# A change to a kernel

A Trainium2 kernel in raw Bass. Each change is traced through the code before it is run; then its result is given, and at the end why.

## The inputs

From the reference program:

~~~python
kernel_name = 'mk_decoder_preln_d2_seqx_r8_105e98'
~~~

The reference program's inputs, by name, type and shape:

~~~text
x: float32 [16, 128, 256]
ctx_1024: float32 [16, 128, 128]
mask_BxS2_bf1: bool [16, 128]
L0_attn_Wqkv: float32 [768, 256]
L0_attn_Wout: float32 [256, 256]
L0_xattn_Wq: float32 [256, 2048]
L0_xattn_Wk: float32 [128, 2048]
L0_xattn_Wv: float32 [128, 2048]
L0_xattn_Wo: float32 [2048, 256]
L0_xattn_gq: float32 [128]
L0_xattn_gk: float32 [128]
L0_ffn_router_weight: float32 [8, 256]
L0_ffn_sh_gate: float32 [1024, 256]
L0_ffn_sh_up: float32 [1024, 256]
L0_ffn_sh_down: float32 [256, 1024]
L0_ffn_r_gate: float32 [128, 256]
L0_ffn_r_up: float32 [128, 256]
L0_ffn_r_down: float32 [256, 128]
L1_attn_Wq: float32 [256, 256]
L1_attn_bq: float32 [256]
L1_attn_Wk: float32 [256, 64]
L1_attn_bk: float32 [64]
L1_attn_Wv: float32 [256, 64]
L1_attn_bv: float32 [64]
L1_attn_Wo: float32 [256, 256]
L1_attn_bo: float32 [256]
L1_xattn_Wq: float32 [256, 2048]
L1_xattn_Wk: float32 [128, 1024]
L1_xattn_Wv: float32 [128, 1024]
L1_xattn_Wo: float32 [2048, 256]
L1_ffn_gate_w: float32 [1024, 256]
L1_ffn_up_w: float32 [1024, 256]
L1_ffn_down_w: float32 [256, 1024]
~~~

## The kernel

This version passes the check below. Parts that the changes do not touch are left out, as marked.

~~~python
import numpy as np
import concourse.bass as bass
from concourse import mybir
from contextlib import ExitStack
F32 = mybir.dt.float32
BF16 = mybir.dt.bfloat16
F32R = mybir.dt.float32r
I32 = mybir.dt.int32
HIGH_BITS = -(1 << 12)
ALU = mybir.AluOpType
ACT = mybir.ActivationFunctionType
AX = mybir.AxisListType
P = 128
BATCHES = 16
PARTS = ((0, 0), (0, 1), (1, 0))
EMBED = 256
# ... lines 17 to 19 left out
def nonneg(count):
    return max(count, 0) if isinstance(count, int) else count
class Chain:
    def __init__(self, engine, sem, per):
        self.engine, self.sem, self.per = engine, sem, per
# ... lines 25 to 42 left out
class Core:
    def __init__(self, nc, ctx):
# ... lines 45 to 61 left out
        self.region = [ctx.enter_context(nc.sbuf_tensor("weights_even", [P, 10240], F32)), None]
        self.banks = [ctx.enter_context(nc.psum_tensor(f"bank{n}", [P, 512], F32)) for n in range(8)]
# ... lines 64 to 71 left out
class Layer:
# ... lines 73 to 86 left out
    def sbuf(self, name, shape, dtype=F32):
        return self.ctx.enter_context(self.nc.sbuf_tensor(f"{self.name}_{name}", shape, dtype))
    def sem(self, name):
        self.used += 1
        return self.core.semaphores[self.parity][self.used - 1]
    def clear_last_layers_semaphores(self, sp):
        last = [s.num for s in self.core.semaphores[1 - self.parity]]
# ... lines 94 to 99 left out
    def dve_normalise(self, dve, b):
        dve.wait_ge(self.hT_filled, nonneg(b))
        dve.tensor_scalar(self.h[:, :], self.core.batch_x(b), self.core.column(self.core.mean, b),
                          self.core.column(self.core.rstd, b), ALU.subtract, ALU.mult)\
# ... lines 104 to 127 left out
class Statistics:
# ... lines 129 to 134 left out
    def dve(self, dve, first, k=1):
        core, columns = self.core, slice(first, first + self.batches)
        for j in range(self.batches):
            last = dve.bn_stats(self.stats[:, j, :], core.batch_x(first + j))
# ... lines 139 to 147 left out
    def pool_rstd(self, pool, first, k=1):
        core, columns = self.core, slice(first, first + self.batches)
# ... lines 150 to 191 left out
def load_weights(sp, core, n, dram, places=None, parts=2):
    columns = dram.shape[1]
    for k in range(parts):
        a, e = columns * k // parts, columns * (k + 1) // parts
        place = places[k] if places else core.region[n % 2][:, a:e]
        sp.dma_start(place[:, 0:e - a], dram[:, a:e], max_dma_last_dim=8192)\
# ... lines 198 to 201 left out
def left_to_next(b):
    return isinstance(b, int) and b >= LEFT_BY_ONE
def batch_there(b):
    return not isinstance(b, int) or 0 <= b < BATCHES
def causal_attention(nc, core, dram, weights, next_weights, high_weights, low_weights):
# ... lines 207 to 214 left out
    with ExitStack() as ctx:
        layer = Layer(core, n, "causal", ctx)
        sem, sbuf = layer.sem, layer.sbuf
        region = core.region[n]
        at = 0
        def place(columns, pattern=None, **sizes):
# ... lines 221 to 225 left out
        wqk = place(EC * 2 * EMBED, "p (c n) -> p c n", c=EC)
        wv, wo = (place(EC * EMBED, "p (c n) -> p c n", c=EC) for k in range(2))
# ... lines 228 to 233 left out
        qk_cos, qk_sin, qk = (place(2 * EMBED) for k in range(3))
        hT = [layer.hT, place(EC * P, "p (c t) -> p c t", c=EC)]
        qT_bf = [sbuf(f"qT_bf{s}", [P, EC, P], BF16) for s in range(2)]
        kT_bf = [sbuf(f"kT_bf{s}", [P, EC, 2, P], BF16) for s in range(2)]
        q_own = [place(EC * 2 * P, "p (c h t) -> p c h t", c=EC, h=2) for s in range(2)]
        kT = [place(EC * P, "p (c t) -> p c t", c=EC) for s in range(2)]
        values = [sbuf(f"values{s}", [P, HEADS, TILE]) for s in range(2)]
        maxima = [sbuf(f"maxima{s}", [P, SLOTS, PER], BF16) for s in range(2)]
        probs = place(SLOTS * PER * P, "p (g x) -> p g x", g=SLOTS)
        outT = place(PER * P, "p (m q) -> p m q", m=PER)
# ... lines 244 to 248 left out
        high_slice = [place(SLICE) for s in range(2)]
# ... lines 250 to 265 left out
        def chunk_at_end_of(t):
            return t + 3 if isinstance(t, int) and t + 3 in range(1, CHUNKS) else None
        def begins(b):
            return isinstance(b, int) and b < 2
# ... lines 270 to 285 left out
        def _(pool):
# ... lines 287 to 294 left out
            def mask_maxima(b, s, pair):
                for j in range(2):
# ... lines 297 to 300 left out
                    with nc.allow_low_precision("the maximum only shifts a softmax's exponents"):
                        pool.tensor_tensor(masked_maxima[g][:, :, :],
                                           maxima[s][:, g, :].unsqueeze(2).to_broadcast([P, PER, P]),
                                           later.unsqueeze(1).to_broadcast([P, PER, P]), ALU.subtract)\
                            .then_inc(maxima_masked, 1)
            def split_weights(b, s):
                part = slice_of(to_split, b)
                pool.wait_ge(weights_high, b + 1)
                pool.tensor_tensor(slice_of(low_weights, b), part, high_slice[s][:, :], ALU.subtract)\
                    .then_inc(weights_low, 1)
                pool.wait_ge(weights_low, b + 1)
                pool.tensor_tensor(slice_of(high_weights, b), part, slice_of(low_weights, b).bitcast(F32),
                                   ALU.subtract).then_inc(weights_split, 1)
# ... lines 314 to 402 left out
        def _(dve):
# ... lines 404 to 446 left out
            def take_high(b, s):
                if isinstance(b, int) and b == 0:
# ... lines 449 to 452 left out
            def step(t, s):
# ... lines 454 to 473 left out
                if isinstance(t, int) and t == 1:
# ... lines 475 to 477 left out
        def _(pe):
# ... lines 479 to 481 left out
            def scores(b, s, pair):
                if pair == 0:
                    if isinstance(b, int) and b == 0:
# ... lines 485 to 625 left out
def pool_round(pool, scratch, out, step, done):
    step(pool.tensor_tensor(scratch.scaled[:, :], scratch.scaled[:, :], scratch.rounder[:, :], ALU.add))
    step(pool.tensor_tensor(scratch.scaled[:, :], scratch.scaled[:, :], scratch.rounder[:, :], ALU.subtract))
# ... lines 629 to 636 left out
def there(i):
    return not isinstance(i, int) or 0 <= i < TOTAL_GROUPS
# ... lines 639 to 650 left out
def normed_cross_attention(nc, core, dram, next_weights, high_weights, low_weights):
# ... lines 652 to 656 left out
    with ExitStack() as ctx:
        layer = Layer(core, n, "cross1", ctx)
        sem, sbuf = layer.sem, layer.sbuf
# ... lines 660 to 666 left out
        probsT = [sbuf(f"{half}_probsT", [P, PER, P], F32R) for half in ("high", "low")]
        heads = [[sbuf(f"{half}_heads{x}", [P, PER, P], F32R) for half in ("high", "low")] for x in range(2)]
        wo_split = [sbuf(f"{half}_wo", [P, HEADS, EMBED], F32R) for half in ("high", "low")]
        context = [sbuf(f"context{s}", [P, P]) for s in range(2)]
        context_halves = [[sbuf(f"{half}_context{s}", [P, P], F32R) for half in ("high", "low")] for s in range(2)]
        high = [sbuf(f"high{s}", [P, EC + 1, P], F32R) for s in range(2)]
        low = [sbuf(f"low{s}", [P, EC + 1, P], F32R) for s in range(2)]
# ... lines 674 to 681 left out
        bank_q, bank_k, bank_qT, bank_kT, bank_scores, bank_probsT, bank_out, bank_y = core.banks
# ... lines 683 to 702 left out
        def fused_weights(k, half):
            return wo_split[half][:, 2 * k:2 * k + 2, :].rearrange("p h n -> p (h n)")
        def loads(b, s):
            return 16 * ((b - s) // 2 + 1) if isinstance(b, int) else (b - s) * 8 + 16
# ... lines 707 to 721 left out
        def _(pool):
# ... lines 723 to 745 left out
            def low_context(b, s):
                pool.wait_ge(context_high, b + 1)
                pool.tensor_tensor(context_halves[s][1][:, :], context[s][:, :],
                                   context_halves[s][0][:, :].bitcast(F32), ALU.subtract).then_inc(context_low, 1)
            def step(t, s):
                for g in range(GROUPS):
# ... lines 752 to 762 left out
                    if isinstance(i, int) and i == -1:
# ... lines 764 to 766 left out
        def _(act):
# ... lines 768 to 770 left out
            def copy_high(b, s):
# ... lines 772 to 774 left out
                act.activation(high[s][:, :, :], bank_kT[:, 0:EMBED + P].rearrange("p (c t) -> p c t", t=P),
# ... lines 776 to 840 left out
        def _(dve):
            def fused_lows(k):
                dve.wait_ge(fused_high, k + 1)
                dve.tensor_tensor(fused_weights(k, 1), fused_banks[k][:, :], fused_weights(k, 0).bitcast(F32),
                                  ALU.subtract).then_inc(fused_low, 1)
# ... lines 846 to 867 left out
            def make_low_heads(i, x):
                dve.wait_ge(heads_high, i + 1)
                dve.tensor_tensor(heads[x][1][:, :, :], four(bank_out), heads[x][0][:, :, :].bitcast(F32),
                                  ALU.subtract).then_inc(heads_low, 1)
            def make_low_probsT(i):
                dve.wait_ge(probsT_high, i + 1)
                dve.tensor_tensor(probsT[1][:, :, :], four(bank_probsT), probsT[0][:, :, :].bitcast(F32), ALU.subtract)\
# ... lines 875 to 883 left out
            def make_low(b, s):
                dve.wait_ge(high_ready, b + 1)
                dve.tensor_tensor(low[s][:, :, :], bank_kT[:, 0:EMBED + P].rearrange("p (c t) -> p c t", t=P),
                                  high[s][:, :, :].bitcast(F32), ALU.subtract).then_inc(halves_ready, 1)
# ... lines 888 to 892 left out
            def update_x(b):
                dve.wait_ge(added, GROUPS * (b + 1))
                dve.tensor_tensor(core.batch_x(b), core.batch_x(b), bank_y[:, 0:EMBED], ALU.add)\
# ... lines 896 to 900 left out
            def step(t, s):
                for g in range(GROUPS):
# ... lines 903 to 929 left out
                    if isinstance(i, int) and i == -1:
# ... lines 931 to 933 left out
        def _(pe):
# ... lines 935 to 954 left out
            def add_halves(out, s, chunks, first_column, g):
                jobs = [(c, a, b) for c in chunks for a, b in PARTS]
                for k, (c, a, b) in enumerate(jobs):
                    at = first_column + c % EC * HEADS * D + g * PER * D
                    half = (high, low)[a][s]
                    last = pe.matmul(out, half[:, c, :], split_weights[b][:, at:at + PER * D],
# ... lines 961 to 1000 left out
            def weigh_context(i, b, s, g):
# ... lines 1002 to 1005 left out
                for m, (a, c) in enumerate(PARTS):
                    last = pe.matmul(bank_out[:, :], context_halves[s][a][:, :],
                                     probsT[c][:, :, :].rearrange("p h q -> p (h q)"),
                                     start=(m == 0), stop=(m == len(PARTS) - 1))
                last.then_inc(out_filled, 1)
            def add_output(i, x, b, s, g):
# ... lines 1012 to 1014 left out
                jobs = [(g * PER + j, j, a, c) for j in range(PER) for a, c in PARTS]
                for m, (h, j, a, c) in enumerate(jobs):
                    last = pe.matmul(bank_y[:, 0:EMBED], heads[x][a][:, j, :], wo_split[c][:, h, :],
# ... lines 1018 to 1047 left out
def pair_there(p):
    return not isinstance(p, int) or 0 <= p < PAIRS
# ... lines 1050 to 1052 left out
INTER = 1024
GATE_UP_JOBS, TURNED_EARLY = 2 * EC * INTER // 512, 4
def gate_up_job(k):
    return k % (2 * EC) // EC, k % EC, k // (2 * EC)
def job_source(weights, k, i):
    w, c, half = gate_up_job(k)
    at = w * EC * INTER + (4 * half + i) * EMBED + c * P
    return weights[:, at:at + P]
def job_target(split, k):
    w, c, half = gate_up_job(k)
    at = w * EC * INTER + c * INTER + half * 512
    return split[:, at:at + 512]
def masked_cross_attention(nc, core, dram, next_weights, quantised_h, split):
# ... lines 1066 to 1076 left out
    with ExitStack() as ctx:
        layer = Layer(core, n, "cross4", ctx)
        sem, sbuf = layer.sem, layer.sbuf
# ... lines 1080 to 1091 left out
        wo_split = [sbuf(f"{half}_wo", [P, HEADS, EMBED], F32R) for half in ("high", "low")]
        areas = [region[:, k * JOBS * P:(k + 1) * JOBS * P] for k in range(6)]
        qT, probs, probsT = ([four(a) for a in areas[2 * k:2 * k + 2]] for k in range(3))
        heads = [[sbuf(f"{half}_heads{x}", [P, JOBS, P], F32R) for half in ("high", "low")] for x in range(2)]
        hT = [[sbuf(f"{half}_hT{s}", [P, EC, BOTH, P], F32R) for half in ("high", "low")] for s in range(2)]
# ... lines 1097 to 1123 left out
        bank_probsT, bank_out, bank_y = core.banks[4], core.banks[5], core.banks[6:8]
# ... lines 1125 to 1145 left out
        def fused_weights(k, half):
            if k < FUSED_QK:
                c, g = k // HEADS_PER_BANK, k % HEADS_PER_BANK
                return wqk_split[half][:, c, g * 512:(g + 1) * 512]
            h = (k - FUSED_QK) * 2
            return wo_split[half][:, h:h + 2, :].rearrange("p h n -> p (h n)")
        def pair_ahead(p):
            return pair_there(p) and (not isinstance(p, int) or BOTH * p < QUANTISED_AHEAD)
        def loads(p, s):
            return 16 * ((p - s) // 2 + 1) if isinstance(p, int) else (p - s) * 8 + 16
# ... lines 1156 to 1175 left out
        def _(pool):
# ... lines 1177 to 1186 left out
            def round_h(q, part):
# ... lines 1188 to 1192 left out
                elif part == 1:
                    pool.wait_ge(h_round_chain, base + 1)
                    pool.tensor_tensor(scaled[:, :], scaled[:, :], rounder[:, :], ALU.subtract)\
# ... lines 1196 to 1313 left out
        def _(dve):
# ... lines 1315 to 1317 left out
            dve.tensor_scalar(key_bias[:, :], core.mask[:, :], 1.0, -NEG, ALU.subtract, ALU.mult)\
# ... lines 1319 to 1359 left out
            def make_low_hT(b, s, k):
                dve.wait_ge(high_ready, b + 1)
                dve.tensor_tensor(hT[s][1][:, :, k, :], bank_h[:, 0:EMBED].rearrange("p (c t) -> p c t", c=EC),
                                  hT[s][0][:, :, k, :].bitcast(F32), ALU.subtract).then_inc(low_ready, 1)
            for k in range(FUSED):
                dve.wait_ge(fused_high, k + 1)
                dve.tensor_tensor(fused_weights(k, 1), core.banks[FUSED_BANKS[k]][:, :],
                                  fused_weights(k, 0).bitcast(F32), ALU.subtract).then_inc(fused_low, 1)
                if k in TURNED_AFTER:
                    make_low_hT(TURNED_AFTER.index(k), 0, TURNED_AFTER.index(k))
            def make_low_heads(i, x):
                dve.wait_ge(heads_high, i + 1)
                dve.tensor_tensor(heads[x][1][:, :, :], four(bank_out), heads[x][0][:, :, :].bitcast(F32),
                                  ALU.subtract).then_inc(heads_low, 1)
# ... lines 1374 to 1385 left out
            def scale_slice(b, k):
                if isinstance(b, int) and b == 0:
# ... lines 1388 to 1391 left out
            def update_x(b, p, s, k):
                dve.wait_ge(added, GROUPS * (p + 1))
                dve.tensor_tensor(core.batch_x(b), core.batch_x(b), bank_y[s][:, k * EMBED:(k + 1) * EMBED],
# ... lines 1395 to 1399 left out
            def make_low_late_weights():
                for k in range(TURNED_EARLY):
                    dve.wait_ge(turned_high, k + 1)
                    dve.tensor_tensor(job_target(split[1], k), core.banks[k][:, :], job_target(split[0], k).bitcast(F32),
                                      ALU.subtract).then_inc(turned_low, 1)
# ... lines 1405 to 1447 left out
        def _(pe):
# ... lines 1449 to 1479 left out
            def project_q(i, p, s, g):
# ... lines 1481 to 1485 left out
                jobs = [(c, a, b) for c in range(EC) for a, b in PARTS]
# ... lines 1487 to 1524 left out
            def add_output(i, x, p, s, g):
# ... lines 1526 to 1528 left out
                jobs = [(k, j, a, b) for k in range(BOTH) for j in range(PER) for a, b in PARTS]
                for m, (k, j, a, b) in enumerate(jobs):
                    last = pe.matmul(bank_y[s][:, k * EMBED:(k + 1) * EMBED], heads[x][a][:, k * PER + j, :],
# ... lines 1532 to 1567 left out
def gated_mlp(nc, core, dram, next_weights):
    n = 2
    INTER, EXPERTS = 1024, 8
    TILES = INTER // P + 1
    QUAD = 4
    QUADS = BATCHES // QUAD
    LAST = TILES - 1
    PER_TILE = 2 * EC * P + EMBED
    ROUTER_AT = TILES * PER_TILE
    COLUMNS = ROUTER_AT + EC * EXPERTS
    STRIP = 32
    with ExitStack() as ctx:
        layer = Layer(core, n, "mlp", ctx)
        sem, sbuf = layer.sem, layer.sbuf
        region = core.region[n % 2]
        split_weights = [sbuf(f"{name}_weights", [P, ROUTER_AT], F32R) for name in ("high", "low")]
# ... lines 1584 to 1587 left out
        hT = [sbuf(f"{name}_hT", [P, EC, QUAD * P], F32R) for name in ("high", "low")]
# ... lines 1589 to 1591 left out
        halves = [[sbuf(f"{name}_inner{s}", [P, QUAD * P], F32R) for name in ("high", "low")] for s in range(2)]
# ... lines 1593 to 1596 left out
        bank_h, bank_y = core.banks[0:2], core.banks[6:8]
# ... lines 1598 to 1615 left out
        def downs(i):
            q, k = divmod(i, TILES)
# ... lines 1618 to 1625 left out
        def _(pool):
            def low_inner(i):
                pool.wait_ge(inner_high, i + 1)
                pool.wait_ge(tile_down, downs(i - 2))
                pool.tensor_tensor(halves[i % 2][1][:, :], inner[i % 2][:, :],
                                   halves[i % 2][0][:, :].bitcast(F32), ALU.subtract).then_inc(inner_low, 1)
# ... lines 1632 to 1637 left out
            for q in range(QUADS):
                for k in range(TILES):
                    low_inner(TILES * q + k)
# ... lines 1641 to 1645 left out
        def _(act):
# ... lines 1647 to 1652 left out
            def high_h(q):
                for c in range(EC):
                    act.wait_ge(layer.hT_filled, EC * q + c + 1)
                    act.wait_ge(tile_filled, TILES * q)
# ... lines 1657 to 1675 left out
            for q in range(QUADS):
                for k in range(TILES):
                    i = TILES * q + k
# ... lines 1679 to 1685 left out
                    if q == 0 and k + 2 < TILES:
# ... lines 1687 to 1689 left out
            high_inner(TILES * QUADS - 1)
        @block.vector
        def _(dve):
            share_step = Chain(dve, share_chain, 3)
            tail_step = Chain(dve, layer.tail_chain, STATISTICS_STEPS)
            def low_weights(k):
                dve.wait_ge(weights_high, k + 1)
                dve.tensor_tensor(of_tile(split_weights[1], k), of_tile(region, k),
                                  of_tile(split_weights[0], k).bitcast(F32), ALU.subtract).then_inc(weights_low, 1)
            def normalise(q, j):
# ... lines 1700 to 1703 left out
                dve.tensor_scalar(h[:, j, :], core.batch_x(b), core.column(core.mean, b), core.column(core.rstd, b),
                                  ALU.subtract, ALU.mult).then_inc(layer.h_ready, 1)
            def low_h(q):
                for c in range(EC):
                    dve.wait_ge(high_ready, EC * q + c + 1)
                    dve.tensor_tensor(hT[1][:, c, :], bank_h[c][:, :], hT[0][:, c, :].bitcast(F32), ALU.subtract)\
# ... lines 1710 to 1720 left out
            def best_two(q):
# ... lines 1722 to 1728 left out
                dve.tensor_tensor(gap[:, :].unsqueeze(2), top[:, :, 1:2], top[:, :, 0:1], ALU.subtract)\
# ... lines 1730 to 1738 left out
            def add_routed(q):
                dve.wait_ge(tile_down, downs(TILES * q))
# ... lines 1741 to 1744 left out
            def update_x(q):
                for j in range(QUAD):
                    dve.wait_ge(tile_down, DOWN_STEPS * q + LAST + j // 2 * 2 + 2)
                    dve.wait_ge(routed_added, QUAD * q + j + 1)
                    dve.scalar_tensor_tensor(core.batch_x(QUAD * q + j), y_of(bank_y, j), 0.5, x_routed[:, j, :],
# ... lines 1750 to 1769 left out
            dve.tensor_tensor(router_side(1), router, router_side(0).bitcast(F32), ALU.subtract)
# ... lines 1771 to 1773 left out
            for q in range(QUADS):
                for k in range(TILES):
                    gate(TILES * q + k)
# ... lines 1777 to 1792 left out
                    if q == 0 and k + 2 < TILES:
# ... lines 1794 to 1798 left out
        def _(pe):
# ... lines 1800 to 1807 left out
            def route_strips(q):
# ... lines 1809 to 1812 left out
                jobs = [(half, c) for half in range(2) for c in range(EC)]
                for m, (half, c) in enumerate(jobs):
                    last = pe.matmul(bank_h[0][0:STRIP, :], router_sides[:, c, :], hT[half][:, c, :],
# ... lines 1816 to 1825 left out
            def gate_and_up(i, k):
                if i < TILES:
                    pe.wait_ge(weights_low, k + 1)
                pe.wait_ge(inner_ready, nonneg(i - 1))
                jobs = [(c, a, b) for c in range(EC) for a, b in PARTS]
# ... lines 1831 to 1836 left out
            def down(q, k):
                i = TILES * q + k
                at = k * PER_TILE + 2 * EC * P
                pe.wait_ge(inner_low, i + 1)
                if k == 0:
                    pe.wait_ge(top_ready, q + 1)
                if k == 1:
                    pe.wait_ge(layer.x_updated, QUAD * q)
                for j in range(QUAD):
                    for m, (a, b) in enumerate(PARTS):
                        if k == 0:
                            start, stop = m == 0, m == len(PARTS) - 1
                        else:
                            start, stop = k == 1 and m == 0 and j % 2 == 0, k == LAST and m == len(PARTS) - 1
                        last = pe.matmul(y_of(bank_h if k == 0 else bank_y, j),
                                         halves[i % 2][a][:, j * P:(j + 1) * P], split_weights[b][:, at:at + EMBED],
                                         start=start, stop=stop, skip_group_check=(k > 0))
                    if k == LAST or j == QUAD - 1:
                        last.then_inc(tile_down, 1)
            turn_h(0)
            for q in range(QUADS):
                route_strips(q)
                for k in range(TILES):
                    gate_and_up(TILES * q + k, k)
                    if k == 0:
                        add_strips(q)
                    if q > 0 and k == 0:
                        down(q - 1, LAST)
                    if k >= 2 and k < LAST:
                        down(q, k - 2)
                if q + 1 < QUADS:
                    turn_h(q + 1)
                down(q, LAST - 2)
                down(q, LAST - 1)
            down(QUADS - 1, LAST)
def grouped_attention(nc, core, dram, next_weights):
# ... lines 1873 to 1881 left out
    with ExitStack() as ctx:
        layer = Layer(core, n, "grouped", ctx)
        sem, sbuf = layer.sem, layer.sbuf
# ... lines 1885 to 1925 left out
        def values_of(s, first, width):
            tiles = values[s].rearrange("p (i x) -> p i x", i=EC)[:, :, 0:P]
            return tiles.rearrange("p i (j e) -> p i j e", e=TILE)[:, :, :, first:first + width]
# ... lines 1929 to 1941 left out
        def _(pool):
# ... lines 1943 to 1968 left out
            def step(t, s):
# ... lines 1970 to 1978 left out
                if isinstance(t, int) and t == -1:
# ... lines 1980 to 1982 left out
        def _(act):
# ... lines 1984 to 2045 left out
            def step(t, s):
# ... lines 2047 to 2049 left out
                if batch_there(t + 2) and not (isinstance(t, int) and t == -2):
# ... lines 2051 to 2066 left out
                if isinstance(t, int) and t == -2:
# ... lines 2068 to 2076 left out
                if isinstance(t, int) and t == 1:
# ... lines 2078 to 2080 left out
        def _(dve):
            heads_step = Chain(dve, heads_chain, 1)
            tail_step = Chain(dve, layer.tail_chain, STATISTICS_STEPS)
            def row_maxima(b, s, c, pair):
                dve.wait_ge(scores_filled, GROUPS * b + SLOTS * c + 2 * pair + 2)
                if isinstance(b, int) and b == 0 and c == 0 and pair == 0:
# ... lines 2087 to 2126 left out
            def step(t, s):
# ... lines 2128 to 2143 left out
                if isinstance(t, int) and t == -1:
                    left.dve(dve, LEFT_BY_QUAD)
                if isinstance(t, int) and t == 1:
# ... lines 2147 to 2150 left out
        def _(pe):
# ... lines 2152 to 2192 left out
            def weigh_values(b, s, c):
                pe.wait_ge(probs_ready, GROUPS * b + SLOTS * (c + 1))
                if c == 0:
                    if isinstance(b, int) and b == 0:
# ... lines 2197 to 2244 left out
            def step(t, s):
# ... lines 2246 to 2261 left out
                    project_heads(t - 2)
                if batch_there(t + 1):
                    scores(t + 1, 1 - s, 0, 0)
                if batch_there(t):
                    scores_transposed(t, s, 1)
                if batch_there(t + 1):
                    scores(t + 1, 1 - s, 0, 1)
                    pe.wait_ge(v_ready, t + 2)
                if batch_there(t - 2):
                    pe.wait_ge(layer.x_updated, t - 1)
                if batch_there(t + 2):
                    turn_h(t + 2)
                if isinstance(t, int) and t == -2:
                    project_bias()
                if batch_there(t - 1):
                    turn_heads(t - 1)
                if batch_there(t):
                    weigh_values(t, s, 0)
                if batch_there(t + 1):
                    turn_maxima(t + 1, 1 - s, 0)
                    scores(t + 1, 1 - s, 1, 0)
            batches(pe, step)
def mx_mlp(nc, core, dram, out, quantised_h, split):
    n = 5
    TILES = INTER // P
    HALVES = INTER // 512
    WEIGHT_JOBS = 3 * EC * INTER // 512
    SCALE_STEPS = 5
    VERY_LAST, PIECES = BATCHES - 1, 2
    PIECE = INTER // HALVES // PIECES
    TILES_A_PIECE = PIECE // P
    with ExitStack() as ctx:
        layer = Layer(core, n, "mx", ctx)
        sem, sbuf = layer.sem, layer.sbuf
        raw = core.region[n % 2]
        w_down = core.region[1 - n % 2][:, 0:EC * INTER].rearrange("p (i n) -> p i n", i=TILES)
        w_gate, w_up = ([w[:, k * EC * INTER:(k + 1) * EC * INTER].rearrange("p (c n) -> p c n", c=EC) for w in split]
                        for k in range(2))
        hT = [sbuf(f"{name}_hT", [P, EC, P], F32R) for name in ("high", "low")]
        scratch = [Scratch(layer, f"inner{j}", INTER // HALVES) for j in range(HALVES)]
        scratch_h = Scratch(layer, "h", EMBED)
        normed = sbuf("normed", [P, EMBED])
        normed_ready = sem("normed_ready")
# ... lines 2305 to 2311 stand in the diff
        weight_banks = [core.banks[k] for k in (5, 6, 7, 3)]
        last_banks = [bank_turn[1], bank_h]
        scale_chain, inner_scaled = sem("scale_chain"), sem("inner_scaled")
        round_chain, inner_rounded = sem("pool_chain"), sem("inner_rounded")
        h_chain, h_scaled, h_pool_chain, h_done = sem("h_chain"), sem("h_scaled"), sem("h_pool_chain"), sem("h_done")
# ... lines 2317 to 2323 stand in the diff
        stored = [sem(f"stored{s}") for s in range(2)]
        left = Statistics(layer, "left", BATCHES - LEFT_BY_PAIR)
        block = ctx.enter_context(nc.Block())
        def late(t):
            return QUANTISED_AHEAD + t - 2 if isinstance(t, int) and 2 <= t < 2 + BATCHES - QUANTISED_AHEAD else None
        def batches(engine, step):
            for t in range(4):
                step(t, t % 2)
            for t in range(4, BATCHES - 3, 2):
                step(t, 0)
                step(t + 1, 1)
            for t in range(BATCHES - 2, BATCHES + 3):
                step(t, t % 2)
        @block.sync
        def _(sp):
            def step(t, s):
                if batch_there(t - 3):
                    sp.wait_ge(result_ready, nonneg(t - 2))
                    sp.dma_start(out[bass.ds(t - 3, 1), :, :].rearrange("b p e -> (b p) e"), result[1 - s][:, :])\
                      .then_inc(stored[1 - s], 16)
            batches(sp, step)
            for s in range(2):
                sp.wait_ge(stored[s], 16 * BATCHES // 2)
        @block.gpsimd
        def _(pool):
            inner_step = Chain(pool, round_chain, 2 * HALVES)
            h_step = Chain(pool, h_pool_chain, 2)
            def round_h(b):
                h_step.start(b - QUANTISED_AHEAD)
                pool.wait_ge(h_scaled, b - QUANTISED_AHEAD + 1)
                pool_round(pool, scratch_h, batch_of(quantised_h, b), h_step, h_done)
            def round_inner(b, s):
                inner_step.start(b)
                pool.wait_ge(innerT_filled, nonneg(HALVES * (b - 1)))
                for j in range(HALVES if b != VERY_LAST else HALVES - 1):
                    pool.wait_ge(inner_scaled, HALVES * b + j + 1)
                    pool_round(pool, scratch[j], inner_q[s][:, j * 512:(j + 1) * 512], inner_step, inner_rounded)
            left.pool_rstd(pool, LEFT_BY_PAIR)
            def step(t, s):
                if late(t) is not None:
                    round_h(late(t))
                if batch_there(t - 1):
                    round_inner(t - 1, 1 - s)
            batches(pool, step)
        @block.scalar
        def _(act):
            def normalise(b):
                act.wait_ge(shift_ready, 1)
                act.wait_ge(h_scaled, b - QUANTISED_AHEAD)
                act.activation(normed[:, :], core.batch_x(b), ACT.Identity, bias=core.column(shift, b),
                               scale=core.column(core.rstd, b)).then_inc(normed_ready, 1)
            def fetch_h(b):
                if isinstance(b, int) and b >= QUANTISED_AHEAD:
                    act.wait_ge(h_done, b - QUANTISED_AHEAD + 1)
                act.wait_ge(layer.hT_filled, nonneg(b))
                act.activation(layer.h[:, :], batch_of(quantised_h, b), ACT.Copy).then_inc(layer.h_ready, 1)
            def turned_to_sbuf(jobs):
                for k in jobs:
                    act.wait_ge(weights_filled, k - TURNED_EARLY + 1)
                    if k < GATE_UP_JOBS:
                        act.activation(job_target(split[0], k), weight_banks[k - TURNED_EARLY][:, :], ACT.Copy)\
                           .then_inc(weights_ready, 1)
                    else:
# ... lines 2387 to 2392 stand in the diff
                act.activation(silu[j][:, :], bank_gate[j][:, :], ACT.Silu).then_inc(silu_ready, 1)
# ... lines 2394 to 2400 stand in the diff
                act.wait_ge(half_filled, nonneg(HALVES * b))
                act.activation(hT[0][:, :, :], bank_h[:, 0:EMBED].rearrange("p (c t) -> p c t", c=EC), ACT.Copy)\
                   .then_inc(high_ready, 1)
# ... lines 2404 to 2410 stand in the diff
            def step(t, s):
                if isinstance(t, int) and t == 1:
                    turned_to_sbuf(range(TURNED_EARLY, GATE_UP_JOBS))
                for j in range(HALVES):
                    if batch_there(t - 1):
                        silu_of_gate(HALVES * (t - 1) + j, j)
                    if batch_there(t - 2) and (t - 2, j) != (VERY_LAST, 1):
                        copy_innerT(t - 2, j)
                if t - 2 == VERY_LAST:
                    for k in range(PIECES):
                        copy_last_piece(k)
                if isinstance(t, int) and t == 1:
                    turned_to_sbuf(range(GATE_UP_JOBS, WEIGHT_JOBS))
                if batch_there(t):
                    copy_high(t)
                if late(t + 1) is not None:
# ... lines 2427 to 2432 stand in the diff
            inner_step = Chain(dve, scale_chain, SCALE_STEPS * HALVES)
            h_step = Chain(dve, h_chain, SCALE_STEPS)
            def scale_h(b):
                dve.wait_ge(normed_ready, b - QUANTISED_AHEAD + 1)
                dve.wait_ge(h_done, b - QUANTISED_AHEAD)
                h_step.start(b - QUANTISED_AHEAD)
                dve_scale(dve, core, normed[:, :], scratch_h, h_step, h_scaled)
            def gate(i, j):
                dve.wait_ge(silu_ready, i + 1)
                dve.tensor_tensor(bank_gate[j][:, :], silu[j][:, :], bank_up[j][:, :], ALU.mult)\
                   .then_inc(inner_ready, 1)
                dve.wait_ge(inner_ready, i + 1)
            def scale_inner(i, j):
                dve.wait_ge(inner_rounded, nonneg(i - HALVES + 1))
                dve_scale(dve, core, bank_gate[j][:, :], scratch[j], inner_step, inner_scaled)
            def round_last_half():
                dve.wait_ge(inner_scaled, HALVES * BATCHES)
                dve.wait_ge(innerT_filled, HALVES * (VERY_LAST - 1))
                for k in range(PIECES):
                    part = slice(k * PIECE, (k + 1) * PIECE)
                    blocks = slice(k * PIECE // BLOCK, (k + 1) * PIECE // BLOCK)
                    scaled, rounder = scratch[1].scaled[:, part], scratch[1].rounder[:, part]
                    dve.tensor_tensor(scaled, scaled, rounder, ALU.add).then_inc(last_chain, 1)
                    dve.wait_ge(last_chain, 2 * k + 1)
                    dve.tensor_tensor(scaled, scaled, rounder, ALU.subtract).then_inc(last_chain, 1)
                    dve.wait_ge(last_chain, 2 * k + 2)
                    dve.tensor_tensor(inner_q[VERY_LAST % 2][:, 512 + k * PIECE:512 + (k + 1) * PIECE]
                                      .rearrange("p (b k) -> p b k", k=BLOCK),
                                      scaled.rearrange("p (b k) -> p b k", k=BLOCK),
                                      scratch[1].scale[:, blocks].unsqueeze(2)
                                      .to_broadcast([P, PIECE // BLOCK, BLOCK]), ALU.mult).then_inc(last_rounded, 1)
            def make_low(b):
                dve.wait_ge(high_ready, b + 1)
                dve.tensor_tensor(hT[1][:, :, :], bank_h[:, 0:EMBED].rearrange("p (c t) -> p c t", c=EC),
                                  hT[0][:, :, :].bitcast(F32), ALU.subtract).then_inc(low_ready, 1)
            def add_to_x(b, s):
                dve.wait_ge(layer.y_filled, b + 1)
                dve.wait_ge(stored[s], nonneg(16 * (b // 2) if isinstance(b, int) else (b - s) * 8))
                dve.tensor_tensor(result[s][:, :], bank_y[:, 0:EMBED], core.batch_x(b), ALU.add)\
                   .then_inc(result_ready, 1)
            left.dve(dve, LEFT_BY_PAIR)
            def make_low_weights():
                for k in range(TURNED_EARLY, GATE_UP_JOBS):
# ... lines 2476 to 2489 stand in the diff
                    inner_step.start(t - 1)
                    for j in range(HALVES):
                        i = HALVES * (t - 1) + j
# ... lines 2493 to 2504 stand in the diff
            def turn_weights(jobs):
                for k in jobs:
                    for i in range(4):
                        last = pe.transpose(weight_banks[k - TURNED_EARLY][:, i * P:(i + 1) * P], job_source(raw, k, i),
                                            core.ident[:, :])
                    last.then_inc(weights_filled, 1)
            def turn_down(jobs):
                for k in jobs:
                    pe.wait_ge(weights_ready, k - TURNED_EARLY - 1)
                    for i in range(4):
                        tile, c = 2 * (k - GATE_UP_JOBS) + i // EC, i % EC
                        at = 2 * EC * INTER + c * INTER + tile * P
                        last = pe.transpose(bank_turn[k % 2][:, i * P:(i + 1) * P], raw[:, at:at + P], core.ident[:, :])
                    last.then_inc(weights_filled, 1)
            turn_weights((4, 5))
            def project(b, j):
                pe.wait_ge(low_ready, b + 1)
                pe.wait_ge(scale_chain, nonneg(SCALE_STEPS * (HALVES * (b - 1) + j) + 4))
                jobs = [(c, x, y) for c in range(EC) for x, y in PARTS]
                for bank, weights in ((bank_gate[j], w_gate), (bank_up[j], w_up)):
                    for m, (c, x, y) in enumerate(jobs):
                        last = pe.matmul(bank[:, :], hT[x][:, c, :], weights[y][:, c, j * 512:(j + 1) * 512],
                                         start=(m == 0), stop=(m == len(jobs) - 1))
# ... lines 2528 to 2534 stand in the diff
                last.then_inc(innerT_filled, 1)
            def turn_h(b):
                pe.wait_ge(low_ready, nonneg(b))
                pe.wait_ge(layer.h_ready, b + 1)
                for c in range(EC):
                    last = pe.transpose(bank_h[:, c * P:(c + 1) * P], layer.h[:, c * P:(c + 1) * P], core.ident[:, :])
                last.then_inc(layer.hT_filled, 1)
            def down(b):
# ... lines 2543 to 2555 stand in the diff
                half = TILES // HALVES
                def tiles_of(k):
# ... lines 2558 to 2563 stand in the diff
                    last.then_inc(last_turned, 1)
                turn_inner(VERY_LAST, s, 0)
                pe.wait_ge(result_ready, VERY_LAST)
                pe.wait_ge(innerT_ready, HALVES * VERY_LAST + 1)
                down_tiles(range(half // 2))
                turn_piece(0)
                down_tiles(range(half // 2, half))
                turn_piece(1)
                for k in range(PIECES):
                    pe.wait_ge(last_copied, k + 1)
                    last = down_tiles(tiles_of(k))
# ... lines 2575 to 2580 stand in the diff
                    if isinstance(t, int) and t == 1 and j == 1:
# ... lines 2582 to 2587 stand in the diff
                    turn_down(range(GATE_UP_JOBS, WEIGHT_JOBS))
                if batch_there(t):
# ... lines 2590 to 2599 stand in the diff
def rotary_tables(tokens, head_dim):
    f32 = np.float32
    inverse = f32(1.0) / f32(10000.0) ** (np.arange(0, head_dim, 2, dtype=f32) / f32(head_dim))
    angles = np.outer(np.arange(tokens, dtype=f32), inverse)
    angles = np.concatenate([angles, angles], axis=-1).astype(f32)
    sign = np.where(np.arange(head_dim) % 2 == 0, -1, 1).astype(f32)
    return [evens_first(a) for a in (np.cos(angles).astype(f32), np.sin(angles).astype(f32) * sign)]
def constants():
    p, f = np.arange(P)[:, None], np.arange(P)[None, :]
    cosine, sine = rotary_tables(P, 16)
    later = np.where(f > p, NEG, 0)
    rows_of_parity = p % 32 // 16 == np.arange(2)[None, :]
    return {
        "identity": np.eye(P, dtype=np.float32),
        "causal_constants": np.concatenate([cosine, sine, later, rows_of_parity], axis=1)
                              .astype(np.float32),
    }
def chunks(w):
    k, n = w.shape
    return w.reshape(k // P, P, n).transpose(1, 0, 2).reshape(P, -1)
def by_head(w):
    k, n = w.shape
    return w.reshape(k, n // P, P).transpose(2, 1, 0).reshape(P, -1)
def per_query_head(w):
    return np.repeat(w.reshape(*w.shape[:-1], 8, 1, 8), 4, axis=-2).reshape(*w.shape[:-1], -1)
def by_slot(w):
    return w.reshape(2, 4, 2, 16, -1).transpose(0, 2, 1, 3, 4).reshape(w.shape)
def by_tile(w):
    return w.reshape(2, 4, 4, 8, -1).transpose(1, 0, 2, 3, 4).reshape(w.shape)
def by_inner_tile(gate, up, down):
    tiles = [slice(k, k + P) for k in range(0, gate.shape[0], P)]
    return [part for t in tiles for part in (chunks(gate[t].T), chunks(up[t].T), chunks(down[:, t].T))]
def packed_weights(v):
    wqkv = v["L0_attn_Wqkv"]
    wq, wk, wv = wqkv.reshape(3, EMBED, EMBED)
    layers = [
        [chunks(np.concatenate([evens_first(wq.T), evens_first(wk.T)], axis=1)), chunks(wv.T),
         chunks(by_slot(v["L0_attn_Wout"].T))],
        [chunks(v["L0_xattn_Wq"]), v["L0_xattn_Wk"], by_head(v["L0_xattn_Wv"]), chunks(v["L0_xattn_Wo"])],
        by_inner_tile(v["L0_ffn_r_gate"], v["L0_ffn_r_up"], v["L0_ffn_r_down"])
        + by_inner_tile(v["L0_ffn_sh_gate"], v["L0_ffn_sh_up"], v["L0_ffn_sh_down"])
        + [chunks(v["L0_ffn_router_weight"].T)],
        [chunks(v["L1_attn_Wq"]), chunks(per_query_head(v["L1_attn_Wk"])), chunks(by_tile(v["L1_attn_Wo"])),
# ... lines 2643 to 2693 left out
~~~

## The check

Each version is built for the chip and then run in the instruction-level simulator with its race detector on. The run must end, and the outputs must be finite and agree with the reference within bounds. A version can fail by a data race, a semaphore race, a deadlock, NaN or inf, wrong values, a read of memory that it has not written, or a refusal by the build. The simulator fills memory that was never written with NaN and refuses most reads of bytes that still belong to an earlier tile.

## Change 1, to the kernel above

~~~diff
--- before.py
+++ after.py
@@ -2305,7 +2305,9 @@
         shift = sbuf("shift", [P, BATCHES])
         silu = [sbuf(f"silu{j}", [P, 512]) for j in range(HALVES)]
         inner_q = [sbuf(f"inner_q{s}", [P, INTER]) for s in range(2)]
-        innerT = sbuf("innerT", [P, TILES, P])
+        last_innerT = sbuf("last_innerT", [P, TILES, P])
+        innerT = [sbuf(f"{half}_innerT", [P, TILES, P], F32R) for half in ("high", "low")]
+        down_split = [sbuf(f"{half}_down", [P, TILES, EMBED], F32R) for half in ("high", "low")]
         result = [sbuf(f"result{s}", [P, EMBED]) for s in range(2)]
         bank_h, bank_turn, bank_y = core.banks[0], core.banks[5:7], core.banks[7]
         bank_gate, bank_up = [core.banks[1], core.banks[3]], [core.banks[2], core.banks[4]]
@@ -2317,7 +2319,8 @@
         weights_filled, weights_ready, weights_low = sem("weights_filled"), sem("weights_ready"), sem("weights_low")
         shift_ready, high_ready, low_ready = sem("shift_ready"), sem("high_ready"), sem("low_ready")
         half_filled, silu_ready, inner_ready = sem("half_filled"), sem("silu_ready"), sem("inner_ready")
-        innerT_filled, innerT_ready = sem("innerT_filled"), sem("innerT_ready")
+        innerT_filled, innerT_ready, innerT_low = sem("innerT_filled"), sem("innerT_ready"), sem("innerT_low")
+        down_high, down_low = sem("down_high"), sem("down_low")
         last_chain, last_rounded = sem("last_chain"), sem("last_rounded")
         last_turned, last_copied = sem("last_turned"), sem("last_copied")
         result_ready = sem("result_ready")
@@ -2387,6 +2390,10 @@
                         m = 2 * (k - GATE_UP_JOBS)
                         act.activation(w_down[:, m:m + 2, :].rearrange("p i n -> p (i n)"), bank_turn[k % 2][:, :],
                                        ACT.Copy).then_inc(weights_ready, 1)
+            def copy_high_down():
+                act.wait_ge(weights_ready, WEIGHT_JOBS - TURNED_EARLY)
+                for m in range(0, TILES, 2):
+                    act.activation(down_split[0][:, m:m + 2, :], w_down[:, m:m + 2, :], ACT.Copy).then_inc(down_high, 1)
             def silu_of_gate(i, j):
                 act.wait_ge(half_filled, i + 1)
                 act.wait_ge(inner_ready, nonneg(i - HALVES + 1))
@@ -2394,7 +2401,8 @@
             def copy_innerT(b, j):
                 act.wait_ge(innerT_filled, HALVES * b + j + 1)
                 act.wait_ge(layer.y_filled, nonneg(b))
-                act.activation(innerT[:, 4 * j:4 * j + 4, :], bank_turn[j].rearrange("p (i t) -> p i t", i=4),
+                place = last_innerT if b == VERY_LAST else innerT[0]
+                act.activation(place[:, 4 * j:4 * j + 4, :], bank_turn[j].rearrange("p (i t) -> p i t", i=4),
                                ACT.Copy).then_inc(innerT_ready, 1)
             def copy_high(b):
                 act.wait_ge(layer.hT_filled, b + 1)
@@ -2404,7 +2412,7 @@
             def copy_last_piece(k):
                 act.wait_ge(last_turned, k + 1)
                 first = TILES // HALVES + TILES_A_PIECE * k
-                act.activation(innerT[:, first:first + TILES_A_PIECE, :],
+                act.activation(last_innerT[:, first:first + TILES_A_PIECE, :],
                                last_banks[k][:, 0:PIECE].rearrange("p (i t) -> p i t", t=P),
                                ACT.Copy).then_inc(last_copied, 1)
             fetch_h(0)
@@ -2427,6 +2435,8 @@
                     normalise(late(t + 1))
                 if batch_there(t + 1):
                     fetch_h(t + 1)
+                if isinstance(t, int) and t == 1:
+                    copy_high_down()
             batches(act, step)
         @block.vector
         def _(dve):
@@ -2476,14 +2486,23 @@
                     dve.wait_ge(weights_ready, k - TURNED_EARLY + 1)
                     dve.tensor_tensor(job_target(split[1], k), weight_banks[k - TURNED_EARLY][:, :],
                                       job_target(split[0], k).bitcast(F32), ALU.subtract).then_inc(weights_low, 1)
+            def make_low_down():
+                for k in range(WEIGHT_JOBS - GATE_UP_JOBS):
+                    dve.wait_ge(down_high, k + 1)
+                    dve.tensor_tensor(down_split[1][:, 2 * k:2 * k + 2, :].rearrange("p i n -> p (i n)"),
+                                      w_down[:, 2 * k:2 * k + 2, :].rearrange("p i n -> p (i n)"),
+                                      down_split[0][:, 2 * k:2 * k + 2, :].rearrange("p i n -> p (i n)").bitcast(F32),
+                                      ALU.subtract).then_inc(down_low, 1)
+            def make_low_innerT(b, j):
+                dve.wait_ge(innerT_ready, HALVES * b + j + 1)
+                dve.tensor_tensor(innerT[1][:, 4 * j:4 * j + 4, :], bank_turn[j].rearrange("p (i t) -> p i t", i=4),
+                                  innerT[0][:, 4 * j:4 * j + 4, :].bitcast(F32), ALU.subtract).then_inc(innerT_low, 1)
             def step(t, s):
                 if isinstance(t, int) and t == 1:
                     make_low_weights()
                     dve.wait_ge(left.rstd_ready, 1)
                     dve.scalar_tensor_tensor(shift[:, LEFT_BY_PAIR:], core.mean[:, LEFT_BY_PAIR:], -1.0,
                                              core.rstd[:, LEFT_BY_PAIR:], ALU.mult, ALU.mult).then_inc(shift_ready, 1)
-                if batch_there(t - 3) and t - 3 != VERY_LAST - 1:
-                    add_to_x(t - 3, 1 - s)
                 if late(t) is not None:
                     scale_h(late(t))
                 if batch_there(t - 1):
@@ -2493,12 +2512,22 @@
                         gate(i, j)
                         if j == 1 and batch_there(t):
                             make_low(t)
+                        if j == 1 and batch_there(t - 2):
+                            make_low_innerT(t - 2, j)
                         scale_inner(i, j)
+                        if j == 0 and batch_there(t - 2):
+                            make_low_innerT(t - 2, j)
+                        if j == 0 and batch_there(t - 3):
+                            add_to_x(t - 3, 1 - s)
                     if t - 1 == VERY_LAST:
                         add_to_x(t - 2, s)
                         round_last_half()
                 elif batch_there(t):
                     make_low(t)
+                if t - 3 == VERY_LAST:
+                    add_to_x(t - 3, 1 - s)
+                if isinstance(t, int) and t == 1:
+                    make_low_down()
             batches(dve, step)
         @block.tensor
         def _(pe):
@@ -2528,7 +2557,7 @@
                 last.then_inc(half_filled, 1)
             def turn_inner(b, s, j):
                 pe.wait_ge(inner_rounded, HALVES * b + j + 1)
-                pe.wait_ge(innerT_ready, nonneg(HALVES * (b - 1) + j + 1))
+                pe.wait_ge(innerT_low, nonneg(HALVES * (b - 1) + j + 1))
                 for m in range(4 * j, 4 * j + 4):
                     last = pe.transpose(bank_turn[j][:, m % 4 * P:(m % 4 + 1) * P], inner_q[s][:, m * P:(m + 1) * P],
                                         core.ident[:, :])
@@ -2543,13 +2572,15 @@
                 pe.wait_ge(result_ready, nonneg(b))
                 for m in range(TILES):
                     if m % 4 == 0:
-                        pe.wait_ge(innerT_ready, HALVES * b + m // 4 + 1)
-                    last = pe.matmul(bank_y[:, 0:EMBED], innerT[:, m, :], w_down[:, m, :],
-                                     start=(m == 0), stop=(m == TILES - 1))
+                        pe.wait_ge(innerT_low, HALVES * b + m // 4 + 1)
+                    for x, y in PARTS:
+                        last = pe.matmul(bank_y[:, 0:EMBED], innerT[x][:, m, :], down_split[y][:, m, :],
+                                         start=(m == 0 and (x, y) == PARTS[0]),
+                                         stop=(m == TILES - 1 and (x, y) == PARTS[-1]))
                 last.then_inc(layer.y_filled, 1)
             def down_tiles(tiles):
                 for m in tiles:
-                    last = pe.matmul(bank_y[:, 0:EMBED], innerT[:, m, :], w_down[:, m, :],
+                    last = pe.matmul(bank_y[:, 0:EMBED], last_innerT[:, m, :], w_down[:, m, :],
                                      start=(m == 0), stop=(m == TILES - 1))
                 return last
             def last_batch(s):
@@ -2558,6 +2589,7 @@
                     return range(half + TILES_A_PIECE * k, half + TILES_A_PIECE * (k + 1))
                 def turn_piece(k):
                     pe.wait_ge(last_rounded, k + 1)
+                    pe.wait_ge(innerT_low, HALVES * VERY_LAST)
                     for i, m in enumerate(tiles_of(k)):
                         last = pe.transpose(last_banks[k][:, i * P:(i + 1) * P], inner_q[s][:, m * P:(m + 1) * P],
                                             core.ident[:, :])
@@ -2575,6 +2607,7 @@
                 last.then_inc(layer.y_filled, 1)
             def step(t, s):
                 if t - 2 == VERY_LAST:
+                    down(t - 3)
                     last_batch(s)
                     return
                 for j in range(HALVES):
@@ -2582,6 +2615,10 @@
                         pe.wait_ge(weights_low, GATE_UP_JOBS - TURNED_EARLY)
                     if batch_there(t - 1):
                         project(t - 1, j)
+                    if j == 0 and batch_there(t - 3):
+                        if isinstance(t, int) and t == 3:
+                            pe.wait_ge(down_low, WEIGHT_JOBS - GATE_UP_JOBS)
+                        down(t - 3)
                     if batch_there(t - 2):
                         turn_inner(t - 2, s, j)
                 if isinstance(t, int) and t == 1:
@@ -2590,10 +2627,6 @@
                     turn_h(t)
                 if isinstance(t, int) and t == 0:
                     turn_weights((6, 7))
-                if batch_there(t - 2):
-                    if isinstance(t, int) and t == 2:
-                        pe.wait_ge(weights_ready, WEIGHT_JOBS - TURNED_EARLY)
-                    down(t - 2)
             batches(pe, step)
 def evens_first(a):
     return a.reshape(*a.shape[:-1], -1, 8, 2).swapaxes(-1, -2).reshape(a.shape)
~~~

### Trace

1. The hunks in order.
 - Buffers: `innerT` (4 KiB per partition) becomes `last_innerT` (4 KiB, F32), two F32R `innerT` halves (8 KiB) and two F32R `down_split` halves (16 KiB).
 - Semaphores: `innerT_low`, `down_high`, `down_low` are added.
 - ACT: `copy_high_down` copies `w_down` to `down_split[0]`.
 - ACT: `copy_innerT` writes `last_innerT` for batch 15, else `innerT[0]`.
 - ACT: `copy_last_piece` writes `last_innerT`.
 - ACT step: `copy_high_down()` at the end of t=1.
 - DVE: `make_low_down` and `make_low_innerT` (reads banks 5 and 6) are new. The early `add_to_x(t - 3, ...)` is removed.
 - DVE step: `make_low_innerT` and `add_to_x` go inside the j loop; `add_to_x` for batch 15 and `make_low_down` go at the end.
 - PE: `turn_inner` waits on `innerT_low` instead of `innerT_ready`.
 - PE: `down` waits on `innerT_low` and runs three products per tile; `down_tiles` reads `last_innerT`.
 - PE: `turn_piece` gains a wait on `innerT_low`.
 - PE step: `down(t - 3)` before `last_batch` at t=17, and in the j=0 trip of every other step with `batch_there(t - 3)`. `down(t - 2)` at the end is removed, with its wait on `weights_ready`.

2. Space and semaphores. Growth is 24 KiB per partition. The odd region's size and the `Scratch` class are in left-out lines, so the total cannot be formed. The length of `core.semaphores[parity]` is also left out.

3. Operands. ACT and DVE write SBUF in F32R; DVE takes one PSUM input (`bank_turn[j]`) and one SBUF input, and the PSUM page's limit is one PSUM tensor input. `make_low_down` has two SBUF inputs, both from partition 0. The matmuls pair F32R with F32R in `down`, and F32 with F32 in `down_tiles`. The output is 256 columns of bank 7. All legal.

4. Is `down_split` written before its first read? `weights_ready` receives 4 increments for jobs 4..7 and 4 for jobs 8..11. `WEIGHT_JOBS - TURNED_EARLY` is 12 - 4 = 8, so `copy_high_down` starts with all of `w_down` written. It gives `down_high` 4 increments, for m = 0, 2, 4, 6. DVE waits k+1 and gives `down_low` 4. PE at t=3 waits `down_low` for 12 - 8 = 4 before `down(0)`. This also replaces the removed `weights_ready` wait. Closed by that wait.

5. Bank and buffer reuse, middle trip t=6. PE: project(5,0), down(3), turn_inner(4,0), project(5,1), turn_inner(4,1), turn_h(6).
 - `turn_inner(4,0)` overwrites bank 5 after `innerT_low >= 7`, which is make_low_innerT(3,0), itself behind the ACT copy of the same bank.
 - ACT `copy_innerT(4,0)` waits `innerT_filled >= 9` and `y_filled >= 4`, so down(3) has finished reading `innerT[0]`.
 - DVE `make_low_innerT(4,0)` waits `innerT_ready >= 9`, hence the same `y_filled` holds before `innerT[1]` is overwritten.
 No two accesses are unordered here.

6. Can the engines wait in a circle at t=6? `down(3)` needs `result_ready >= 3` (add_to_x(2), DVE step 5) and `innerT_low` 7 and 8 (DVE step 5). DVE step 6 runs gate(10,0), scale_inner, make_low_innerT(4,0), add_to_x(3), gate(11,1), make_low(6), make_low_innerT(4,1), scale_inner. gate(10,0) needs the silu of project(5,0), which comes first on PE. make_low_innerT(4,0) needs turn_inner(4,0), next after down(3). make_low(6) needs `copy_high(6)`, after `copy_innerT(4,1)` on ACT, which needs turn_inner(4,1) and nothing later from DVE. No cycle in the middle.

7. First trips. t=1: DVE has no make_low_innerT, since t-2 = -1. t=2: turn_inner(0,0) waits `nonneg(-1)` = 0. Bank 5 still held down-weight jobs, but project(1,0) precedes it and waits `low_ready >= 2`, which follows copy_high(1), issued on ACT after the `turned_to_sbuf` of jobs 8..11. The Trainium skill (PSUM page) calls ScalarE's queue strict FIFO. t=3: down(0) needs `innerT_low` 1 and 2, from DVE step 2. Closed.

8. Trips near the end. `batches` runs `range(BATCHES - 2, BATCHES + 3)`, that is t = 14, 15, 16, 17, 18.
 - t=16: PE runs project(15,0), down(13), turn_inner(14,0), project(15,1), turn_inner(14,1). DVE runs make_low_innerT(14,0) and (14,1), add_to_x(13), then add_to_x(14), which waits `y_filled >= 15`.
 - t=17: PE runs down(14): `result_ready >= 14` and `innerT_low` 29 and 30 have been met. It then enters last_batch. turn_inner(15,s,0) waits `innerT_low >= 29`; turn_piece waits 30. copy_innerT(15,0) waits `y_filled >= 15`, given by down(14). `result_ready >= 15` comes from add_to_x(14).
 All satisfiable, and `return` leaves the step.

9. How many increments does `innerT_low` ever get? `make_low_innerT` is called only inside `if batch_there(t - 1)` with `batch_there(t - 2)`, so t = 2..16, two each: 15 × 2 = 30. At t=17, `batch_there(16)` is false. The maximum is 30, equal to `HALVES * VERY_LAST`.

10. What does PE do at t=18? The early exit tests `t - 2 == VERY_LAST`; 16 is not 15, so the j loop runs. `if batch_there(t - 1)` is 17, false. The new line `if j == 0 and batch_there(t - 3):` evaluates batch_there(15), and `0 <= 15 < 16` is true. t is not 3, so `down(15)` is emitted. In the earlier version the step tested t-1, t-2 and t, all past 15 at t=18, so nothing ran.
 Does an enclosing condition exclude it? The lines from `def step` to the `turn_inner` call are all visible between the diff and the listing, and none does.

11. Does down(15) pass its waits? `pe.wait_ge(result_ready, nonneg(15))` holds. At m=0, `pe.wait_ge(innerT_low, HALVES * b + m // 4 + 1)` asks for 2·15 + 0 + 1 = 31. Step 9 gives 30 as the final count, and no other printed line increments it. Nothing clears or raises that semaphore later in this last layer's printed code. PE therefore stops on 31 for ever.

12. Can the other engines finish? DVE at t=18 runs add_to_x(15) with `y_filled >= 16`, supplied by last_batch, so the final store can be made and the output may even be right. PE's stream still never ends, and the block cannot complete.

13. Weighing. The one certain fault is the extra down(15) at t=18, a wait for 31 on a semaphore that reaches 30, independent of schedule. Nothing else traced shows a race or wrong value earlier; an SBUF overflow at the build is possible but cannot be summed. The forecast is a hang on the tensor engine at the end of the last layer.

Verdict before the run: it deadlocks (chance of passing: 3 in 100).

### Result

The version deadlocked.

~~~text
DeadlockException: Deadlock detected!
simulate(): machine quiescent with 40 timeline(s) still parked — deadlock:
  core 0 I-25089: parked on SemWait { wait: SyncWait { sync_type: semaphore, id: 189, ant_name: Some("layer_odd_26"), wait_mode: sem_ge_imm, wait_value: Some(31), wait_reg: None }, receive_overhead_ns: 29 }
  core 0 I-
~~~

## Trying a fix

Steps 9 to 11 found this: the parked `wait_value` 31 on `layer_odd_26` matches the first `innerT_low` wait in `down(15)` at t=18. Batch 15 belongs to `last_batch`, so the call needs excluding; another increment would only admit a wrong duplicate product. The message is cut after this timeline.

~~~diff
--- before.py
+++ after.py
@@ -2616,5 +2616,5 @@
                     if batch_there(t - 1):
                         project(t - 1, j)
-                    if j == 0 and batch_there(t - 3):
+                    if j == 0 and batch_there(t - 3) and t - 3 != VERY_LAST:
                         if isinstance(t, int) and t == 3:
                             pe.wait_ge(down_low, WEIGHT_JOBS - GATE_UP_JOBS)
~~~

PE now emits nothing at t=18. The loop calls `down` for batches 0 to 13, t=17 calls `down(14)`, and `last_batch` handles 15, so `y_filled` gets 16 increments and `innerT_low` is asked for at most 30. The DVE uses of `batch_there(t - 3)` in its j loop are already limited to t at most 16. No buffer or semaphore is added. The remaining risk is a race or value fault that the deadlock hid. Chance of passing: 90 in 100.

The patched version passed the check.

The pass confirms that batch 15 needs no further `down` call; the patched version was not run on a chip. The patch cures the fault and gives up no overlap and no part of the change. The cause's word "only" is too narrow: `down(15)` waits for `result_ready` at `nonneg(b)`, that is 15, so with another increment it could also overwrite `bank_y` before `add_to_x(15)` has read it. One more increment would not end the hang either: at m = 4 the same call waits for `innerT_low` at 32.

## Why change 1 failed

A wait must not exceed the increments issued; the code's own counts give the rule. Before change 1 the step called `down(t - 2)`, whose batch 15 falls at t = 17, where the early `return` excluded it. Moving the call to `down(t - 3)` shifted batch 15 past that `return`. A chip would hang too: the Trainium skill's page on debugging hangs names unsatisfiable semaphore waits as a cause.

The trace in hindsight. The forecast was right, and by the real cause; steps 9 to 11 decided it. The patched version's pass settles the doubts of step 2 for the build: the 24 KiB of growth and the three added semaphores fit. It also bears out steps 5 to 8 for the simulator, since the patch changes only the condition on the t = 18 call. Step 12's remark that the output may be right was not tested on the failing version.

To carry over. When a pipelined call moves to a later step, recheck the special case that excluded the last batch: run the drain steps by hand and compare the largest wait with the total of increments.
